# A change to a kernel

A Trainium2 kernel in raw Bass. Each change is traced through the code before it is run; then its result is given, and at the end why.

## The inputs

From the reference program:

~~~python
kernel_name = 'mk_conv_preact_d2_conv_nchw384_r2_e15f68'
~~~

The reference program's inputs, by name, type and shape:

~~~text
x: float32 [16, 192, 32, 32]
L0_conv_in_proj_w: float32 [844, 192]
L0_conv_conv_w: float32 [448, 1, 3, 3]
L0_conv_conv_b: float32 [448]
L0_conv_dt_bias: float32 [12]
L0_conv_A_log: float32 [12]
L0_conv_D: float32 [12]
L0_conv_norm_w: float32 [384]
L0_conv_norm_b: float32 [384]
L0_conv_out_proj_w: float32 [192, 384]
L1_conv_W_proj: float32 [416, 192]
L1_conv_b_proj: float32 [416]
L1_conv_A_log: float32 [192, 16]
L1_conv_D: float32 [192]
L1_conv_dt_bias: float32 [192]
L1_conv_W_out: float32 [192, 192]
L1_conv_b_out: float32 [192]
~~~

## The kernel

This version passes the check below. Parts that the changes do not touch are left out, as marked.

~~~python
from contextlib import ExitStack
import concourse.bass as bass
from concourse import mybir
ALU = mybir.AluOpType
ACT = mybir.ActivationFunctionType
F32 = mybir.dt.float32
BF16 = mybir.dt.bfloat16
AX_X = mybir.AxisListType.X
P = 128
B, C, H, W = 16, 192, 32, 32
L = H * W
Q = 128
NCH = L // Q
CB_ = C - P
GROUP = 6
NG = C // GROUP
GEPS = 1e-5
LEPS = 1e-5
DI = 384
NS = 32
NH = 12
HD = 32
XM = DI // P
CONVD = DI + 2 * NS
PROJ0 = 2 * DI + 2 * NS + NH
# ... lines 26 to 30 left out
PROJ1 = 2 * C + 2 * S1
DG = P // S1
NDG = C // DG
HALF = L // 2
CPH = HALF // Q
UNITS = 2 * NDG
SLOTS = UNITS
# ... lines 38 to 46 stand in the diff
TAIL_AT = 6
COL_DB, COL_D, COL_B, COL_C = C, 2 * P, 2 * C, 2 * C + P
WCOLS = 2 * C + 2 * P
PIECE = (0, 2)
MID = 1
P1_TILES = (("dA", 0), ("xdB", 0), ("xdB", 1), ("xA", 0), ("B", 0), ("C", 0), ("dA", 1), ("xA", 1), ("B", 1), ("C", 1))
# ... lines 53 to 59 left out
        self.sem, self.per_image = sem, per_image
    def at(self, n, k):
        return n * self.per_image + k
# ... lines 63 to 69 left out
def build(nc, scratch, x_d, inw_d, cw_d, cb_d, dtb_d, alog0_d, d0_d, nw_d, nb_d, outw_d,
          wp_d, bp_d, alog1_d, d1_d, dtb1_d, wo_d, bo_d, out_d):
    with ExitStack() as ctx:
        def sb(name, shape, dt=F32):
            return ctx.enter_context(nc.sbuf_tensor(name, shape, dt))
        def sem(name):
            return ctx.enter_context(nc.semaphore(name))
        def sig(name, per_image):
            return Signal(sem(name), per_image)
        bank = [ctx.enter_context(nc.psum_tensor(f"bank{i}", [P, 512], F32)) for i in range(8)]
# ... lines 80 to 85 stand in the diff
        P1_BANKS = (3, 4, 5, 6, 7, 0, 5, 6, 7, 5)
        ident = sb("ident", [P, P])
        identb = sb("identb", [P, P], BF16)
        upper = sb("upper", [P, P])
# ... lines 90 to 96 left out
        wt0b = sb("wt0b", [CB_, PROJ0])
        wo0 = sb("wo0", [P, XM, C])
        wt1a = sb("wt1a", [P, WCOLS])
        wt1b = sb("wt1b", [CB_ + 2, WCOLS])
# ... lines 101 to 112 stand in the diff
        d1c = sb("d1c", [P, 2])
        boc = sb("boc", [P, 2])
        xa = sb("xa", [P, L])
        xb = sb("xb", [CB_, L])
# ... lines 117 to 122 left out
        gd = sb("gd", [P, 2])
        gq = sb("gq", [P, 2])
        gv = sb("gv", [P, 2])
        gr = sb("gr", [P, 2])
# ... lines 127 to 133 stand in the diff
        dte = sb("dte", [P, NCH, NH])
        dtl = sb("dtl", [P, NCH, NH])
        dtu = sb("dtu", [P, NCH, NH])
        dt0 = sb("dt0", [P, NCH, NH])
# ... lines 138 to 143 left out
        xtok = sb("xtok", [P, 2, DI + NS])
        cbt = sb("cbt", [P, 2, Q])
        att = sb("att", [P, 2, NH, Q])
        xw = sb("xw", [P, 2, DI])
        state = sb("state", [NS, DI])
# ... lines 149 to 154 left out
        yzt = sb("yzt", [P, 2, XM, Q])
        x1a = [sb(f"x1a{p}", [P, L]) for p in range(2)]
        x1b = [sb(f"x1b{p}", [CB_, L]) for p in range(2)]
        xcm = [sb(f"xcm{p}", [P, 3, HALF]) for p in range(2)]
        brep = [sb(f"brep{p}", [P, L]) for p in range(2)]
        crep = [sb(f"crep{p}", [P, L]) for p in range(2)]
        delta = sb("delta", [P, 3, HALF])
        u1 = sb("u1", [P, 3, HALF])
        drep = sb("drep", [P, RING, HALF])
        urep = sb("urep", [P, RING, HALF])
        decay = sb("decay", [P, 2, HALF])
        hst = sb("hst", [P, 3, HALF])
# ... lines 167 to 174 stand in the diff
        s_const = sem("constants_made")
        s_pool = sem("pool_constants")
        s_wload = sem("weights_loaded")
        s_wps = sem("weight_transposed")
        s_wev = sem("weight_copied")
        s_prep = sem("weights_prepared")
# ... lines 181 to 184 left out
        gvar_ps = sig("gvar_ps", 2)
        gve_ready = sig("gve_ready", 2)
        grstd_ready = sig("grstd_ready", 2)
        xn_ready = sig("xn_ready", 4)
# ... lines 189 to 194 stand in the diff
        dtl_ready = sig("dtl_ready", 1)
        da_ready = sig("da_ready", 1)
        cs_ps = sig("cs_ps", 1)
        csum_ready = sig("csum_ready", 1)
# ... lines 199 to 239 left out
        decay_ready = sig("decay_ready", UNITS)
        scanned = sig("scanned", UNITS)
        carried = sig("carried", NDG)
        hc_ready = sig("hc_ready", UNITS)
# ... lines 244 to 252 stand in the diff
        dve_mid_steps = sig("dve_mid_steps", DVE_MID_STEPS)
        act_mid_steps = sig("act_mid_steps", ACT_MID_STEPS)
        block = ctx.enter_context(nc.Block())
        def bc(ap, shape):
            return ap.to_broadcast(shape)
        def chunk_at(s, stage):
            c, odd = divmod(s - SSD_AT - stage, 2)
# ... lines 260 to 268 left out
        nat0 = attv[:, 0:7 * C].rearrange("p (r c) -> p r c", c=C)
        nato = attv[:, 7 * C:11 * C].rearrange("p (r c) -> p r c", c=DI)
        natp = attv[:, 11 * C:15 * C].rearrange("p (r c) -> p r c", c=C)
        natw = y0[:, 0, :].rearrange("p (r c) -> p r c", c=C)
        jobs = []
        for r in range(7):
            n = min(P, PROJ0 - r * P)
            parts = [(0, n, r * P if r < 3 else ZD + (r - 3) * P)]
            if r == 6:
                parts = [(0, 2 * NS, ZD + DI), (2 * NS, NH, DI)]
            for c0, kn, dst in ((0, P, wt0a), (P, CB_, wt0b)):
                jobs.append((nat0[0:n, r, c0:c0 + kn], n, kn, [(dst[0:kn, d:d + w], s, w) for s, w, d in parts]))
        for r in range(2):
            n = P if r == 0 else CB_
            for m in range(XM):
                jobs.append((nato[0:n, r, m * P:(m + 1) * P], n, P, [(wo0[:, m, r * P:r * P + n], 0, n)]))
        for r in range(4):
            n = min(P, PROJ1 - r * P)
            for c0, kn, dst in ((0, P, wt1a), (P, CB_, wt1b)):
                outs = [(dst[0:kn, r * P:r * P + n], 0, n)]
                if r == 1:
                    outs = [(dst[0:kn, P:P + CB_], 0, CB_), (dst[0:kn, COL_D:COL_D + CB_], CB_, CB_)]
                if r == 2:
                    outs = [(dst[0:kn, COL_D + CB_:COL_D + P], 0, CB_), (dst[0:kn, COL_DB:COL_DB + CB_], CB_, CB_)]
                if r == 3:
                    outs = [(dst[0:kn, d:d + P].rearrange("p (n d) -> p n d", d=DG), s0, S1) for s0, d in ((0, COL_B), (S1, COL_C))]
                jobs.append((natp[0:n, r, c0:c0 + kn], n, kn, outs))
        for r in range(2):
            n = P if r == 0 else CB_
            for c0, kn, dst in ((0, P, wo1a), (P, CB_, wo1b)):
                outs = [(dst[k0:k0 + kn, r * P:r * P + n], 0, n) for k0 in ((0,) if kn == P else (0, CB_))]
# ... lines 300 to 306 left out
        def _(sp):
            n = [0]
            def load(dst, src):
                sp.dma_start(dst, src, allow_slow_non_contiguous=True).then_inc(s_wload, 16)
                n[0] += 1
            def load_x(k):
                sp.dma_start(xa[:, :], x_d[k, 0:P, :]).then_inc(x_loaded.sem, 16)
                sp.dma_start(xb[:, :], x_d[k, P:C, :]).then_inc(x_loaded.sem, 16)
# ... lines 315 to 318 left out
            load(nato[0:CB_, 1, :], outw_d[P:C, :])
# ... lines 320 to 322 left out
            load(natw[0:CB_, 1, :], wo_d[P:C, :])
            load(cw[:, 0:XM, :], cw_d[0:DI, :].rearrange("(m p) t -> p m t", p=P))
            load(cb[:, 0:XM], cb_d[0:DI].rearrange("(m p) -> p m", p=P))
            for h in range(2):
                load(cw[h * 2 * NS:(h + 1) * 2 * NS, XM, :], cw_d[DI:CONVD, :])
                load(cb[h * 2 * NS:(h + 1) * 2 * NS, XM:XM + 1], cb_d[DI:CONVD].rearrange("(p a) -> p a", a=1))
# ... lines 329 to 336 left out
            load(d1c[:, 0:1], d1_d[0:P].rearrange("(p a) -> p a", a=1))
            for h in range(2):
                load(d1c[h * CB_:(h + 1) * CB_, 1:2], d1_d[P:C].rearrange("(p a) -> p a", a=1))
            sp.wait_ge(s_const, 1)
            load(boc[:, 0:1], bo_d[0:P].rearrange("(p a) -> p a", a=1))
            load(boc[0:CB_, 1:2], bo_d[P:C].rearrange("(p a) -> p a", a=1))
            bp = bp_d.rearrange("(a n) -> a n", a=1)
            for d, s0, w in ((0, 0, C), (COL_D, C, P), (COL_DB, C + P, CB_)):
                load(wt1b[CB_:CB_ + 1, d:d + w], bp[:, s0:s0 + w])
            load(bbc[CB_:CB_ + 1, :], bp[:, 2 * C:2 * C + 2 * S1])
# ... lines 347 to 349 left out
            def keep(par, which, src, piece, done):
                if piece == MID:
                    for h in range(2):
                        sp.dma_start(scratch[par, which, P:C, h * HALF:(h + 1) * HALF],
                                     src[h * CB_:(h + 1) * CB_, MID, :]).then_inc(done.sem, 16)
                else:
                    h = piece // 2
                    sp.dma_start(scratch[par, which, 0:P, h * HALF:(h + 1) * HALF], src[:, piece, :]).then_inc(done.sem, 16)
            def read_repeated(b, i, par, prev):
                hf, g = i // NDG, i % NDG
                if i == 0:
                    sp.wait_ge(kept_first.sem, kept_first.at(b, 16 * 6))
                elif i >= RING or prev:
                    sp.wait_ge(scanned.sem, scanned.at(b, i - RING + 1))
                for which, (dst, read) in enumerate(((drep, delta_read), (urep, u_read))):
                    if which == 1 and i == NDG - 1:
                        sp.wait_ge(kept_second.sem, kept_second.at(b, 16 * 2))
                    src = scratch[par, which, g * DG:(g + 1) * DG, hf * HALF:(hf + 1) * HALF]
                    sp.dma_start(dst[:, i % RING, :], bc(src.unsqueeze(0), [S1, DG, HALF])).then_inc(read[i % RING].sem, 16)
# ... lines 369 to 375 stand in the diff
                        if s == MID_STORE_AT:
                            sp.wait_ge(delta_ready.sem, delta_ready.at(b, 2))
                            keep(par, 0, delta, 2, kept_second)
                            sp.wait_ge(u1_second.sem, u1_second.at(b, 1))
                            keep(par, 1, u1, 2, kept_second)
                        read_repeated(b, s, par, end)
                    if load_next and s == PRE_AT + RING:
                        sp.wait_ge(x1_ready.sem, x1_ready.at(b + 1, 2 * NCH))
                        load_x(b + 2)
                if first:
                    sp.wait_ge(delta_ready.sem, delta_ready.at(b + 1, 1))
                    for piece in (0, MID):
                        keep(1 - par, 0, delta, piece, kept_first)
                    sp.wait_ge(u1_first.sem, u1_first.at(b + 1, 1))
                    for piece in (0, MID):
# ... lines 391 to 393 left out
            with sp.Fori(0, (B - 4) // 2) as i:
# ... lines 395 to 400 left out
            sp.wait_ge(stored.sem, B * 32)
        @block.gpsimd
        def _(pool):
# ... lines 404 to 409 left out
            nc.gpsimd.memset(boc[:, :], 0.0).then_inc(s_const, 1)
            pool.wait_ge(s_const, 1)
            made_before(nc.gpsimd.memset(xnb[CB_:CB_ + 2, :], 1.0))
            for t in (ident, identb, maskneg):
# ... lines 414 to 418 left out
            for t in cpad + [bcpad]:
                made_before(nc.gpsimd.memset(t[:, :, :], 0.0))
            for t in (ident, identb):
# ... lines 422 to 436 left out
            pool.wait_ge(s_prep, PREPS)
# ... lines 438 to 440 left out
            def scaled_x(n, c):
# ... lines 442 to 446 left out
                nc.gpsimd.tensor_tensor(xw[:, c % 2, :].rearrange("p (h d) -> p h d", d=HD),
                                        xtok[:, c % 2, 0:DI].rearrange("p (h d) -> p h d", d=HD),
                                        bc(wend[:, c, :].unsqueeze(2), [P, NH, HD]), ALU.mult).then_inc(xw_ready.sem, 1)
            def attention(n, c, h0, h1):
# ... lines 451 to 453 left out
                nc.gpsimd.tensor_tensor(a, a, bc(cbt[:, c % 2, :].unsqueeze(1), [P, h1 - h0, Q]),
                                        ALU.mult).then_inc(att_ready.sem, 1)
# ... lines 456 to 475 left out
            def second_half(n, s, par):
                if s == 4:
                    pool.wait_ge(delta_ready.sem, delta_ready.at(n, 2))
                    nc.gpsimd.tensor_tensor(u1[:, 2, :], delta[:, 2, :], xcm[par][:, 2, :], ALU.mult).then_inc(u1_second.sem, 1)
            def states_by_c(n, i, par, prev):
# ... lines 481 to 488 left out
                nc.gpsimd.tensor_tensor(hc[:, i % 2, :], hst[:, i % 3, :], crep[par][:, hf * HALF:(hf + 1) * HALF],
                                        ALU.mult).then_inc(hc_ready.sem, 1)
            def run(b, par, scan, end, first):
                for s in range(SLOTS if scan or first else 2):
# ... lines 493 to 499 left out
                    if first:
# ... lines 501 to 503 left out
        def _(act):
            nc.scalar.preload_act_table_set(EXP_LN)
            for j, (_, n, kn, outs) in enumerate(jobs):
                act.wait_ge(s_wps, j + 1)
                for dst, s, w in outs:
                    src = bank[j % 8][0:kn, s:s + w]
                    if len(dst.shape) == 3:
                        src = bc(src.unsqueeze(2), [kn, w, DG])
                    nc.scalar.copy(dst, src).then_inc(s_wev, 1)
            act.wait_ge(s_wload, 16 * NLOADS)
            for s0, d in ((0, COL_B), (S1, COL_C)):
                nc.scalar.copy(wt1b[CB_:CB_ + 1, d:d + P].rearrange("p (n d) -> p n d", d=DG),
# ... lines 516 to 518 left out
            act.wait_ge(s_prep, PREPS)
            def copy_fill(n, k):
                ps = bank[FILL_BANKS[k % 3]]
                act.wait_ge(fill_ps.sem, fill_ps.at(n, k + 1))
                if k == 6:
                    ins = nc.scalar.copy(dtx[:, :, :].rearrange("p c h -> p (c h)"), ps[:, 0:NCH * NH])
                elif k == 4:
                    ins = nc.scalar.copy(bcpad[:, 1:17, 1:W + 1], ps[:, :].rearrange("p (r w) -> p r w", w=W))
                elif k == 5:
                    nc.scalar.copy(bcpad[0:64, 17, 1:W + 1], ps[0:64, 0:W])
                    ins = nc.scalar.copy(bcpad[64:P, 0, 1:W + 1], ps[64:P, 0:W])
                else:
                    m, h = FILL_TILES[k]
                    ins = nc.scalar.copy(cpad[m][:, 1 + 16 * h:17 + 16 * h, 1:W + 1],
                                         ps[:, :].rearrange("p (r w) -> p r w", w=W))
                ins.then_inc(fill_copied.sem, 1)
            def exp_rows(n, c, r):
# ... lines 536 to 540 left out
                for k in range(HPB):
                    h = HPB * r + k
                    ins = nc.scalar.activation(att[:, c % 2, h, :], bank[ROW_BANKS[r]][:, k * Q:(k + 1) * Q], ACT.Exp,
                                               bias=ncs[:, c, h:h + 1])
                ins.then_inc(row_exp.sem, 1)
            def first_block(n, s, step, par, last, again):
                for k, at in enumerate(FILL_AT):
                    if s == at + 1:
                        copy_fill(n, k)
                if s == 10:
                    act.wait_ge(dtx_ready.sem, dtx_ready.at(n, 1))
                    step(nc.scalar.activation(dte[:, :, :], dtx[:, :, :], ACT.Abs))
                    nc.scalar.activation(dte[:, :, :], dte[:, :, :], ACT.Exp, scale=-1.0).then_inc(dte_ready.sem, 1)
                    act.wait_ge(dte_ready.sem, dte_ready.at(n, 1))
                    nc.scalar.activation(dtl[:, :, :], dte[:, :, :], ACT.Ln, bias=1.0).then_inc(dtl_ready.sem, 1)
                if s == 12:
                    act.wait_ge(csum_ready.sem, csum_ready.at(n, 1))
# ... lines 558 to 576 stand in the diff
                    if c >= 2:
                        act.wait_ge(o0_ps.sem, o0_ps.at(n, c - 1))
                    for m in range(XM):
                        ins = nc.scalar.activation(yzt[:, c % 2, m, :], bank[B_CBT][:, (m + 1) * Q:(m + 2) * Q],
                                                   ACT.Identity, bias=nbc[:, m:m + 1], scale=nwc[:, m:m + 1])
# ... lines 582 to 587 left out
                if c >= 0:
# ... lines 589 to 593 left out
                    nc.scalar.copy(xtok[:, c % 2, :], bank[B_XY][:, 0:DI + NS]).then_inc(xt_copied.sem, 1)
                    act.wait_ge(cb_ps.sem, cb_ps.at(n, c + 1))
                    if c >= 2:
                        act.wait_ge(att_ready.sem, att_ready.at(n, 2 * (c - 1)))
                    nc.scalar.copy(cbt[:, c % 2, :], bank[B_CBT][:, 0:Q]).then_inc(cbt_copied.sem, 1)
                for k in range(EARLY):
                    if s == PRE_AT + P1_AT[k] + 1:
# ... lines 601 to 612 stand in the diff
                if what == "xdB":
                    rows_h = slice(h * CB_, (h + 1) * CB_)
                    nc.scalar.copy(xcm[par][rows_h, MID, :], ps[0:CB_, :])
                    nc.scalar.copy(delta[rows_h, MID, :], ps[CB_:P, :]).then_inc(p1_copied.sem, 1)
                else:
                    dst = {"dA": delta[:, PIECE[h], :], "xA": xcm[par][:, PIECE[h], :],
                           "B": brep[par][:, h * HALF:(h + 1) * HALF], "C": crep[par][:, h * HALF:(h + 1) * HALF]}[what]
                    nc.scalar.copy(dst, ps[:, :]).then_inc(p1_copied.sem, 1)
            def softplus_parts(n, h, step):
                cc = slice(0, 2) if h == 0 else slice(2, 3)
# ... lines 623 to 627 left out
                nc.scalar.activation(sp_l[:, cc, :], sp_e[:, cc, :], ACT.Ln, bias=1.0).then_inc(spl_ready.sem, 1)
# ... lines 629 to 637 left out
            def copy_y(n, q, prev):
                hf, k = q // YQ, q % YQ
                act.wait_ge(y_sum_ps.sem, y_sum_ps.at(n, YG * (q + 1)))
                if q == 0 and prev:
                    act.wait_ge(y1t_ps.sem, y1t_ps.at(n - 1, NCH))
                nc.scalar.copy(y1[:, CPH * hf:CPH * (hf + 1), k * YG * DG:(k + 1) * YG * DG],
                               bank[B_YSUM][:, 0:CPH * YG * DG].rearrange("p (c d) -> p c d", d=YG * DG)).then_inc(y1_copied.sem, 1)
            def run(b, par, scan, end, first):
                step = Steps(act, act_steps, b + 1)
                mid_step = Steps(act, act_mid_steps, b)
                for s in range(SLOTS if scan or first else TAIL_AT + NCH + 1):
                    if scan:
                        second_half(b, s, par, mid_step)
                    if first:
                        first_block(b + 1, s, step, 1 - par, scan, end)
                    if scan:
                        read = delta_read[s % RING]
                        act.wait_ge(read.sem, read.at(b, 16 * (s // RING + 1)))
                        if s >= 2 or end:
# ... lines 657 to 660 left out
                        if 2 <= s < NDG + 2:
                            act.wait_ge(scanned.sem, scanned.at(b, s - 1))
                            nc.scalar.copy(carry[:, s - 2:s - 1], hst[:, (s - 2) % 3, HALF - 1:HALF]).then_inc(carried.sem, 1)
                        for q in range(2 * YQ - 1):
                            if s == YG * (q + 1) + 2:
                                copy_y(b, q, end)
# ... lines 667 to 672 stand in the diff
        def _(dve):
# ... lines 674 to 682 stand in the diff
            def channel_stats(t, k, n, h):
                return nc.vector.bn_stats(st[0:n, k, h, :], t[:, h * HALF:(h + 1) * HALF])
            def channel_moments():
                nc.vector.memset(spare[:, :], 0.0)
                nc.vector.bn_aggr(mv[:, 0, :], st[:, 0, :, :].rearrange("p a s -> p (a s)")).then_inc(stats_ready.sem, 1)
                nc.vector.bn_aggr(mv[0:CB_, 1, :], st[0:CB_, 1, :, :].rearrange("p a s -> p (a s)")).then_inc(stats_ready.sem, 1)
            def group_deviation(n, g, step):
                dve.wait_ge(gmean_ps.sem, gmean_ps.at(n, g + 1))
                step(nc.vector.tensor_scalar(gm[:, :], bank[3][:, 0:2], 1.0 / GROUP, None, ALU.mult))
                step(nc.vector.tensor_tensor(gd[:, :], mv[:, :, 0], gm[:, :], ALU.subtract))
                step(nc.vector.tensor_tensor(gd[:, :], gd[:, :], gd[:, :], ALU.mult))
                nc.vector.tensor_tensor(gq[:, :], gd[:, :], mv[:, :, 1], ALU.add).then_inc(gdev_ready.sem, 1)
            def group_variance(n, g):
                dve.wait_ge(gvar_ps.sem, gvar_ps.at(n, g + 1))
                nc.vector.tensor_scalar(gv[:, :], bank[4][:, 0:2], 1.0 / GROUP, GEPS, ALU.mult, ALU.add).then_inc(gve_ready.sem, 1)
            def normalise_groups(n, g, ta, tb):
                dve.wait_ge(grstd_ready.sem, grstd_ready.at(n, g + 1))
                nc.vector.tensor_scalar(xna[:, :], ta, gm[:, 0:1], gr[:, 0:1], ALU.subtract, ALU.mult).then_inc(xn_ready.sem, 1)
                nc.vector.tensor_scalar(xnb[0:CB_, :], tb, gm[0:CB_, 1:2], gr[0:CB_, 1:2],
                                        ALU.subtract, ALU.mult).then_inc(xn_ready.sem, 1)
# ... lines 703 to 714 stand in the diff
                    ins = nc.vector.scalar_tensor_tensor(accv, win, cw[:, m, t:t + 1], accv, ALU.mult, ALU.add)
                if t < 8:
                    step(ins)
                else:
                    ins.then_inc(conv_done.sem, 1)
            def softplus(v, e, l, u, out, step):
                step(nc.vector.tensor_scalar(u, e, 1.0, None, ALU.add))
                step(nc.vector.scalar_tensor_tensor(u, u, -1.0, e, ALU.add, ALU.subtract))
                step(nc.vector.tensor_tensor(u, l, u, ALU.subtract))
                return nc.vector.scalar_tensor_tensor(out, v, 0.0, u, ALU.max, ALU.add)
            def carry_state(n, c, step):
                sv = state[:, :].rearrange("p (h d) -> p h d", d=HD)
                dve.wait_ge(state_ps.sem, state_ps.at(n, c + 1))
                if c == 0:
                    nc.vector.tensor_copy(state[:, :], bank[B_STATE][0:NS, 0:DI]).then_inc(state_ready.sem, 1)
                    return
                step(nc.vector.tensor_tensor(sv, sv, bc(cexp[0:NS, 1, c, :].unsqueeze(2), [NS, NH, HD]), ALU.mult))
                nc.vector.tensor_tensor(state[:, :], state[:, :], bank[B_STATE][0:NS, 0:DI], ALU.add).then_inc(state_ready.sem, 1)
            def from_state(n, c):
                dve.wait_ge(inter_ps.sem, inter_ps.at(n, c))
                nc.vector.tensor_tensor(yint[:, c % 2, :].rearrange("p (h d) -> p h d", d=HD),
                                        bank[B_STATE][:, 0:DI].rearrange("p (h d) -> p h d", d=HD),
                                        bc(cexp[:, 0, c, :].unsqueeze(2), [P, NH, HD]), ALU.mult).then_inc(yint_ready.sem, 1)
            def chunk_output(n, c, step):
# ... lines 739 to 743 left out
                else:
                    dve.wait_ge(yint_ready.sem, yint_ready.at(n, c))
                    ins = nc.vector.tensor_tensor(y0[:, c % 2, :], yint[:, c % 2, :], bank[B_XY][:, 0:DI], ALU.add)
# ... lines 747 to 751 left out
                nc.vector.tensor_scalar(lve[:, c % 2:c % 2 + 1], lmv[:, c % 2, 1:2], LEPS, None, ALU.add).then_inc(lve_ready.sem, 1)
            def normalise(n, c):
                dve.wait_ge(lrs_ready.sem, lrs_ready.at(n, c + 1))
                nc.vector.tensor_scalar(y0[:, c % 2, :], y0[:, c % 2, :], lmv[:, c % 2, 0:1], lrs[:, c % 2:c % 2 + 1],
                                        ALU.subtract, ALU.mult).then_inc(ynorm_ready.sem, 1)
            def gate(n, c):
# ... lines 758 to 760 left out
                nc.vector.tensor_tensor(yz, yz, bank[B_GATE][:, 0:DI], ALU.mult).then_inc(gated.sem, 1)
            def residual(n, c, par):
                dve.wait_ge(o0_ps.sem, o0_ps.at(n, c + 1))
                t = slice(c * Q, (c + 1) * Q)
                nc.vector.tensor_tensor(x1a[par][:, t], bank[B_OUT][:, 0:Q], xa[:, t], ALU.add).then_inc(x1_ready.sem, 1)
                nc.vector.tensor_tensor(x1b[par][:, t], bank[B_OUT][0:CB_, Q:2 * Q], xb[:, t], ALU.add).then_inc(x1_ready.sem, 1)
            def first_block_soon(n, s, step, par, last, again):
# ... lines 768 to 775 left out
                if s == 9:
                    dve.wait_ge(fill_copied.sem, fill_copied.at(n, 7))
                    nc.vector.tensor_tensor(dtx[:, :, :], dtx[:, :, :], bc(dtb[:, :].unsqueeze(1), [P, NCH, NH]),
                                            ALU.add).then_inc(dtx_ready.sem, 1)
                if s == 11:
                    dve.wait_ge(dtl_ready.sem, dtl_ready.at(n, 1))
                    step(softplus(dtx[:, :, :], dte[:, :, :], dtl[:, :, :], dtu[:, :, :], dt0[:, :, :], step))
                    nc.vector.tensor_tensor(da0[:, :, :], dt0[:, :, :], bc(aneg0[:, :].unsqueeze(1), [P, NCH, NH]),
                                            ALU.mult).then_inc(da_ready.sem, 1)
# ... lines 785 to 790 left out
                if s == 13:
# ... lines 792 to 794 left out
                    nc.vector.tensor_tensor(wend[:, :, :], wend[:, :, :], dt0[:, :, :], ALU.mult).then_inc(wend_ready.sem, 1)
# ... lines 796 to 819 left out
                if s == PRE_AT + 4:
                    normalise_groups(n, 1, x1a[par][:, :], x1b[par][:, :])
            def first_block_later(n, s, step, par, again):
# ... lines 823 to 829 left out
                if 0 <= s - CONV_AT < len(TAPS):
                    for k in range(sum(TAPS[:s - CONV_AT]), sum(TAPS[:s - CONV_AT + 1])):
                        conv_tap(n, k, step)
                c = chunk_at(s, SSD_LAST)
                if c in (CPH - 1, NCH - 1):
                    h = c // CPH
                    dve.wait_ge(x1_ready.sem, x1_ready.at(n, 2 * (c + 1)))
                    channel_stats(x1a[par], 0, P, h)
                    ins = channel_stats(x1b[par], 1, CB_, h)
# ... lines 839 to 843 left out
                if s == PRE_AT + 8:
                    dve.wait_ge(delta_ready.sem, delta_ready.at(n, 1))
                    dve.wait_ge(p1_copied.sem, p1_copied.at(n, 4))
                    nc.vector.tensor_tensor(u1[:, 0:2, :], delta[:, 0:2, :], xcm[par][:, 0:2, :], ALU.mult).then_inc(u1_first.sem, 1)
            def softplus_piece(n, h, step):
                cc = slice(0, 2) if h == 0 else slice(2, 3)
# ... lines 850 to 852 left out
            def inputs(b, i, par):
# ... lines 854 to 861 left out
                nc.vector.tensor_tensor(w, w, brep[par][:, hf * HALF:(hf + 1) * HALF], ALU.mult).then_inc(w_made.sem, 1)
            def scan_unit(n, i, prev):
# ... lines 864 to 867 left out
                    dve.wait_ge(hc_ready.sem, hc_ready.at(n, i - 2))
                    if 3 <= i < NDG + 3:
                        dve.wait_ge(carried.sem, carried.at(n, i - 2))
                if hf:
# ... lines 872 to 895 stand in the diff
                for s in range(SLOTS if scan or first else TAIL_AT + NCH + 1):
                    if first:
                        first_block_soon(b + 1, s, step, 1 - par, scan, end)
                    if s == 0:
                        if end:
                            scan_unit(b - 1, UNITS - 1, False)
                    elif scan:
                        scan_unit(b, s - 1, end)
                    if scan:
# ... lines 905 to 914 stand in the diff
            passes(dve, run)
        @block.tensor
        def _(pe):
            pe.wait_ge(s_const, 2)
            pe.wait_ge(s_wload, 16 * NLOADS)
            for j, (src, n, kn, outs) in enumerate(jobs):
                if j >= 8:
                    pe.wait_ge(s_wev, copies[j - 8])
                nc.tensor.transpose(bank[j % 8][0:kn, 0:n], src, ident[0:n, 0:n]).then_inc(s_wps, 1)
            pe.wait_ge(s_prep, PREPS)
            pe.wait_ge(s_wev, copies[-1] + 2)
            def mm(out, lhsT, rhs, start, stop):
                return nc.tensor.matmul(out, lhsT, rhs, start=start, stop=stop, skip_group_check=True)
            def group_sum(out, stats):
                for m in range(2):
                    mm(out[:, m:m + 1], ga[:, m * P:(m + 1) * P], stats[0], True, False)
                    ins = mm(out[:, m:m + 1], gb[:, m * P:(m + 1) * P], stats[1], False, True)
# ... lines 932 to 938 left out
            def fill(n, k):
# ... lines 940 to 942 left out
                if k >= 3:
                    pe.wait_ge(fill_copied.sem, fill_copied.at(n, k - 2))
                if k == 6:
                    for c in range(NCH):
                        t = slice(c * Q, (c + 1) * Q)
                        o = ps[:, c * NH:(c + 1) * NH]
                        mm(o, xna[:, t], wt0a[:, DI:ZD], True, False)
                        ins = mm(o, xnb[0:CB_, t], wt0b[:, DI:ZD], False, True)
                elif k in (4, 5):
                    w0 = ZD + DI
                    for h, (t0, w) in enumerate(((0, HALF), (HALF, HALF)) if k == 4 else ((HALF, W), (HALF - W, W))):
                        o = ps[64 * h:64 * (h + 1), 0:w]
                        mm(o, wt0a[:, w0:w0 + 2 * NS], xna[:, t0:t0 + w], True, False)
                        ins = mm(o, wt0b[:, w0:w0 + 2 * NS], xnb[0:CB_, t0:t0 + w], False, True)
                else:
                    m, h = FILL_TILES[k]
                    w0 = ZD + m * P
                    t = slice(h * HALF, (h + 1) * HALF)
                    mm(ps[:, :], wt0a[:, w0:w0 + P], xna[:, t], True, False)
                    ins = mm(ps[:, :], wt0b[:, w0:w0 + P], xnb[0:CB_, t], False, True)
                ins.then_inc(fill_ps.sem, 1)
            def rows(n, c, r):
                ps = bank[ROW_BANKS[r]]
                for k in range(HPB):
                    h = HPB * r + k
                    nc.tensor.matmul(ps[:, k * Q:(k + 1) * Q], bc(csum[:, 0, c, h:h + 1], [P, P]), ident[:, :],
                                     start=(k == 0), stop=False, is_transpose=True, skip_group_check=True)
                mm(ps[:, :].rearrange("p (h q) -> p h q", q=Q), identb[:, :],
                   bc(maskneg[:, :].unsqueeze(1), [P, HPB, Q]), False, True).then_inc(row_ps.sem, 1)
            def transposed_x(n, c):
                t = slice(c * Q, (c + 1) * Q)
                if c == CPH:
                    pe.wait_ge(silu_done.sem, silu_done.at(n, 2 * XM + 4))
# ... lines 976 to 979 left out
                nc.tensor.transpose(bank[B_XY][:, DI:DI + NS], bs[:, t], ident[0:NS, 0:NS]).then_inc(xt_ps.sem, 1)
            def b_by_c(n, c):
# ... lines 982 to 986 left out
                mm(bank[B_CBT][:, 0:Q], bs[:, t], cs_[:, t], True, True).then_inc(cb_ps.sem, 1)
            def own_state(n, c):
# ... lines 989 to 991 left out
                mm(bank[B_STATE][0:NS, 0:DI], xtok[:, c % 2, DI:DI + NS], xw[:, c % 2, :], True, True).then_inc(state_ps.sem, 1)
            def from_state(n, c):
                pe.wait_ge(state_ready.sem, state_ready.at(n, c))
                mm(bank[B_STATE][:, 0:DI], cs_[:, c * Q:(c + 1) * Q], state[:, :], True, True).then_inc(inter_ps.sem, 1)
            def chunk_output(n, c):
                t = slice(c * Q, (c + 1) * Q)
# ... lines 998 to 1001 left out
                for m in range(XM):
                    mm(bank[B_XY][:, m * P:(m + 1) * P], xs[m][:, t], diagd[:, m, :], m == 0, False)
                pe.wait_ge(att_ready.sem, att_ready.at(n, 2 * (c + 1)))
                for h in range(NH):
                    ins = mm(bank[B_XY][:, h * HD:(h + 1) * HD], att[:, c % 2, h, :],
                             xtok[:, c % 2, h * HD:(h + 1) * HD], False, h == NH - 1)
                ins.then_inc(y_ps.sem, 1)
            def transposed_y(n, c):
# ... lines 1010 to 1014 left out
                for m in range(XM):
                    ins = nc.tensor.transpose(bank[B_CBT][:, (m + 1) * Q:(m + 2) * Q],
                                              y0[:, c % 2, m * P:(m + 1) * P], ident[:, :])
                ins.then_inc(yt_ps.sem, 1)
            def gate(n, c):
                t = slice(c * Q, (c + 1) * Q)
                if c >= 1:
                    pe.wait_ge(gated.sem, gated.at(n, c))
                for m in range(XM):
                    o = bank[B_GATE][:, m * Q:(m + 1) * Q]
                    mm(o, wt0a[:, m * P:(m + 1) * P], xna[:, t], True, False)
                    ins = mm(o, wt0b[:, m * P:(m + 1) * P], xnb[0:CB_, t], False, True)
                ins.then_inc(z_ps.sem, 1)
            def projected(n, c):
# ... lines 1029 to 1031 left out
                for m, w in enumerate((P, CB_)):
                    for j in range(XM):
                        ins = mm(bank[B_OUT][0:w, m * Q:(m + 1) * Q], wo0[:, j, m * P:m * P + w], yzt[:, c % 2, j, :],
                                 j == 0, j == XM - 1)
                ins.then_inc(o0_ps.sem, 1)
            def first_block(n, s, again):
# ... lines 1038 to 1040 left out
                    group_means(n, 0)
                if s == 2:
                    group_variances(n, 0)
                for k, at in enumerate(FILL_AT):
                    if s == at:
# ... lines 1046 to 1051 stand in the diff
                    w = NCH * NH
                    mm(bank[B_CSUM][:, 0:w], upper[:, :], da0[:, :, :].rearrange("p c h -> p (c h)"), True, True)
                    mm(bank[B_CSUM][:, w:2 * w], ones[:, :], da0[:, :, :].rearrange("p c h -> p (c h)"), True, True).then_inc(cs_ps.sem, 1)
                c = chunk_at(s, 0)
                if c >= 0:
                    if c == 0:
                        pe.wait_ge(silu_done.sem, silu_done.at(n, XM + 4))
# ... lines 1059 to 1089 left out
            def project(n, k):
                what, h = P1_TILES[k]
                o = bank[P1_BANKS[k]]
                c0 = {"xA": 0, "xdB": P, "dA": COL_D, "B": COL_B, "C": COL_C}[what]
                t = slice(h * HALF, (h + 1) * HALF)
                mm(o[:, :], wt1a[:, c0:c0 + P], xna[:, t], True, False)
                mm(o[:, :], wt1b[:, c0:c0 + P], xnb[:, t], False, True).then_inc(p1_ps.sem, 1)
# ... lines 1097 to 1106 left out
            def sum_states(n, i, prev):
# ... lines 1108 to 1115 left out
                for c in range(CPH):
                    o = c * YG * DG + g * DG
                    ins = mm(bank[B_YSUM][:, o:o + DG], hc[:, i % 2, c * Q:(c + 1) * Q], sel[:, :], True, True)
                ins.then_inc(y_sum_ps.sem, 1)
            def run(b, par, scan, end, first):
                for s in range(SLOTS if scan or first else TAIL_AT + NCH + 1):
                    if s < 3:
                        if end:
                            sum_states(b - 1, UNITS - 3 + s, False)
                    elif scan:
                        sum_states(b, s - 3, end)
                    if end:
                        k = s - TAIL_AT
                        if k == 0:
                            pe.wait_ge(y1_copied.sem, y1_copied.at(b - 1, 2 * YQ))
# ... lines 1131 to 1149 stand in the diff
                    if first:
                        first_block(b + 1, s, end if scan else None)
# ... lines 1152 to 1164 stand in the diff
        ("L0_conv_D", (NH,)), ("L0_conv_norm_w", (DI,)), ("L0_conv_norm_b", (DI,)),
        ("L0_conv_out_proj_w", (C, DI)), ("L1_conv_W_proj", (PROJ1, C)), ("L1_conv_b_proj", (PROJ1,)),
        ("L1_conv_A_log", (C, S1)), ("L1_conv_D", (C,)), ("L1_conv_dt_bias", (C,)),
        ("L1_conv_W_out", (C, C)), ("L1_conv_b_out", (C,))]
def kernel(**inputs):
# ... lines 1170 to 1179 left out
    args.append(nc.dram_tensor("out_0_dram", (B, C, L), _mybir.dt.float32, kind="ExternalOutput").ap())
    scratch = nc.dram_tensor("scratch", (2, 2, C, L), _mybir.dt.float32, kind="Internal").ap()
    build(nc, scratch, *args)
    r = _run(nc, [arrays], core_ids=[0])
    return r.results[0]["out_0_dram"].reshape(B, C, H, W)
~~~

## The check

Each version is built for the chip and then run in the instruction-level simulator with its race detector on. The run must end, and the outputs must be finite and agree with the reference within bounds. A version can fail by a data race, a semaphore race, a deadlock, NaN or inf, wrong values, a read of memory that it has not written, or a refusal by the build. The simulator fills memory that was never written with NaN and refuses most reads of bytes that still belong to an earlier tile.

## Change 1, to the kernel above

~~~diff
--- before.py
+++ after.py
@@ -38,9 +38,10 @@
 FILLS = 9
 FILL_AT = (4, 4, 5, 5, 6, 6, 7, 9, 9)
 CONV_AT = 6
-TAPS = (5, 5, 5, 5, 5, 5, 5, 3, 6, 3, 3, 3, 3, 3, 3, 1)
-CONV_GROUPS = ((0, 0), (1, 0), (3, 0), (2, 0), (0, 1), (1, 1), (2, 1))
-SSD_AT = 15
+TAPS = (4, 4, 5, 5, 5, 4, 6, 5, 3, 3, 3, 3, 4)
+CONV_GROUPS = ((0, 0), (1, 0), (2, 0), (0, 1), (1, 1), (2, 1))
+BC_TAPS = {9: (0, 5), 10: (5, 9)}
+SSD_AT = 14
 SSD_LAST = 9
 PRE_AT = SSD_AT + 2 * (NCH - 1) + SSD_LAST
 P1_AT = (4, 4, 5, 5, 6, 7)
@@ -80,6 +81,7 @@
         B_GATE, B_OUT, B_YSUM = 0, 1, 2
         B_XY, B_CBT, B_STATE = 3, 4, 5
         B_YT = 0
+        B_BC = 6
         FILL_BANKS = (3, 4, 5)
         B_CSUM = 3
         ROW_BANKS = (6, 6, 7)
@@ -101,12 +103,15 @@
         bbc = sb("bbc", [CB_ + 1, 2 * S1])
         wo1a = sb("wo1a", [P, C])
         wo1b = sb("wo1b", [P, C])
+        wod1a = sb("wod1a", [P, C])
+        wod1b = sb("wod1b", [P, C])
         cw = sb("cw", [P, XM + 1, 9])
         cb = sb("cb", [P, XM + 1])
         dtb = sb("dtb", [P, NH])
         aneg0 = sb("aneg0", [P, NH])
         dcol = sb("dcol", [P, XM])
         diagd = sb("diagd", [P, XM, P])
+        diagbc = sb("diagbc", [P, 9, P])
         nwc = sb("nwc", [P, XM])
         nbc = sb("nbc", [P, XM])
         aneg1 = sb("aneg1", [P, NDG])
@@ -127,7 +132,6 @@
         cpad = [sb(f"cpad{m}", [P, H + 2, W + 2]) for m in range(XM)]
         bcpad = sb("bcpad", [P, H // 2 + 2, W + 2])
         xs = [sb(f"xs{m}", [P, L]) for m in range(XM)]
-        bcacc = sb("bcacc", [P, HALF])
         bs = sb("bs", [NS, L])
         cs_ = sb("cs_", [NS, L])
         dtx = sb("dtx", [P, NCH, NH])
@@ -167,8 +171,8 @@
         carry = sb("carry", [P, NDG])
         hc = sb("hc", [P, 2, HALF])
         y1 = sb("y1", [P, NCH, C])
-        y1ta = sb("y1ta", [P, 2, Q])
-        y1tb = sb("y1tb", [P, 2, Q])
+        y1ta = xw[:, 0, 0:2 * Q].rearrange("p (k q) -> p k q", q=Q)
+        y1tb = xw[:, 1, 0:2 * Q].rearrange("p (k q) -> p k q", q=Q)
         attv = att[:, :, :, :].rearrange("p a h q -> p (a h q)")
         sp_e = attv[:, 0:3 * HALF].rearrange("p (c d) -> p c d", d=HALF)
         sp_l = attv[:, 3 * HALF:6 * HALF].rearrange("p (c d) -> p c d", d=HALF)
@@ -189,6 +193,7 @@
         fill_ps = sig("fill_ps", FILLS)
         fill_copied = sig("fill_copied", FILLS)
         conv_done = sig("conv_done", len(CONV_GROUPS))
+        bc_ps = sig("bc_ps", 1)
         silu_done = sig("silu_done", 2 * XM + 4)
         dtx_ready = sig("dtx_ready", 1)
         dte_ready = sig("dte_ready", 1)
@@ -244,9 +249,9 @@
         y_sum_ps = sig("y_sum_ps", UNITS)
         y1_copied = sig("y1_copied", 2 * YQ)
         y1t_ps = sig("y1t_ps", NCH)
-        y1t_made = sig("y1t_made", NCH)
+        y1t_copied = sig("y1t_copied", NCH)
         o1_ps = sig("o1_ps", NCH)
-        out_ready = sig("out_ready", 2 * NCH)
+        out_ready = sig("out_ready", NCH)
         stored = sig("stored", 32)
         dve_steps = sig("dve_steps", DVE_STEPS)
         act_steps = sig("act_steps", ACT_STEPS)
@@ -369,7 +374,7 @@
             def traffic(b, par, scan, end, first, load_next):
                 for s in range(SLOTS):
                     if end and s == TAIL_AT + NCH + RING:
-                        sp.wait_ge(out_ready.sem, out_ready.at(b - 1, 2 * NCH))
+                        sp.wait_ge(out_ready.sem, out_ready.at(b - 1, NCH))
                         sp.dma_start(out_d[b - 1, 0:P, :], x1a[1 - par][:, :]).then_inc(stored.sem, 16)
                         sp.dma_start(out_d[b - 1, P:C, :], x1b[1 - par][:, :]).then_inc(stored.sem, 16)
                     if scan:
@@ -558,19 +563,6 @@
                     nc.scalar.activation(lndt[:, :, :], lndt[:, :, :], ACT.Ln).then_inc(lndt_ready.sem, 1)
                     nc.scalar.activation(cexp[:, :, :, :], csum[:, :, :, :], ACT.Exp).then_inc(cexp_ready.sem, 1)
                     nc.scalar.activation(wend[:, :, :], wend[:, :, :], ACT.Exp).then_inc(wexp_ready.sem, 1)
-                if s in SILU_AT:
-                    half = SILU_AT.index(s)
-                    act.wait_ge(conv_done.sem, conv_done.at(n, (4, 7)[half]))
-                    for m in range(XM):
-                        v = xs[m][:, half * HALF:(half + 1) * HALF]
-                        nc.scalar.activation(v, v, ACT.Silu, bias=cb[:, m:m + 1]).then_inc(silu_done.sem, 1)
-                    if half == 0:
-                        for h in range(2):
-                            for k, dst in enumerate((bs, cs_)):
-                                r = 64 * h + NS * k
-                                nc.scalar.activation(dst[:, h * HALF:(h + 1) * HALF], bcacc[r:r + NS, :], ACT.Silu,
-                                                     bias=cb[r:r + NS, XM:XM + 1]).then_inc(silu_done.sem, 1)
-                    nc.scalar.preload_act_table_set(EXP_LN)
                 c = chunk_at(s, 6)
                 if c >= 0:
                     act.wait_ge(yt_ps.sem, yt_ps.at(n, c + 1))
@@ -601,12 +593,27 @@
                         copy_projected(n, k, par, last, again)
                 if s == PRE_AT + 6:
                     softplus_parts(n, 0, step)
+            def silu(n, s):
+                if s in SILU_AT:
+                    half = SILU_AT.index(s)
+                    act.wait_ge(conv_done.sem, conv_done.at(n, XM * (half + 1)))
+                    for m in range(XM):
+                        v = xs[m][:, half * HALF:(half + 1) * HALF]
+                        nc.scalar.activation(v, v, ACT.Silu, bias=cb[:, m:m + 1]).then_inc(silu_done.sem, 1)
+                    if half == 0:
+                        act.wait_ge(bc_ps.sem, bc_ps.at(n, 1))
+                        for h in range(2):
+                            for k, dst in enumerate((bs, cs_)):
+                                r = 64 * h + NS * k
+                                nc.scalar.activation(dst[:, h * HALF:(h + 1) * HALF], bank[B_BC][r:r + NS, :], ACT.Silu,
+                                                     bias=cb[r:r + NS, XM:XM + 1]).then_inc(silu_done.sem, 1)
+                    nc.scalar.preload_act_table_set(EXP_LN)
             def copy_projected(n, k, par, last, again):
                 act.wait_ge(p1_ps.sem, p1_ps.at(n, k + 1))
                 if k == 0 and last:
                     act.wait_ge(kept_second.sem, kept_second.at(n - 1, 16 * 2))
                 if k == 0 and again:
-                    act.wait_ge(y1t_made.sem, y1t_made.at(n - 2, NCH))
+                    act.wait_ge(y1t_copied.sem, y1t_copied.at(n - 2, NCH))
                     act.wait_ge(hc_ready.sem, hc_ready.at(n - 2, UNITS))
                 what, h = P1_TILES[k]
                 ps = bank[P1_BANKS[k]]
@@ -667,6 +674,23 @@
                     if end:
                         if s == 2:
                             copy_y(b - 1, 2 * YQ - 1, False)
+                        k = s - TAIL_AT
+                        if 0 <= k < NCH:
+                            h = k // CPH
+                            r = slice(h * CB_, (h + 1) * CB_)
+                            act.wait_ge(y1t_ps.sem, y1t_ps.at(b - 1, k + 1))
+                            if k >= 2:
+                                act.wait_ge(o1_ps.sem, o1_ps.at(b - 1, k - 1))
+                            nc.scalar.copy(y1ta[:, k % 2, :], bank[B_YT][:, 0:Q])
+                            nc.scalar.copy(y1tb[r, k % 2, :], bank[B_YT][r, Q:2 * Q]).then_inc(y1t_copied.sem, 1)
+                        if 1 <= k <= NCH:
+                            act.wait_ge(o1_ps.sem, o1_ps.at(b - 1, k))
+                            t = slice((k - 1) * Q, k * Q)
+                            nc.scalar.activation(x1a[1 - par][:, t], bank[B_OUT][:, 0:Q], ACT.Identity, bias=boc[:, 0:1])
+                            nc.scalar.activation(x1b[1 - par][:, t], bank[B_OUT][0:CB_, Q:2 * Q], ACT.Identity,
+                                                 bias=boc[0:CB_, 1:2]).then_inc(out_ready.sem, 1)
+                    if first:
+                        silu(b + 1, s)
                 assert not first or step.done == ACT_STEPS, step.done
             passes(act, run)
         @block.vector
@@ -674,9 +698,13 @@
             dve.wait_ge(s_const, 2)
             nc.vector.tensor_reduce(sel[:, :], ident[:, :].rearrange("p (n d) -> p d n", d=DG), AX_X, ALU.add).then_inc(s_prep, 1)
             dve.wait_ge(s_wload, 16 * NLOADS)
+            for t in range(9):
+                nc.vector.tensor_scalar(diagbc[:, t, :], ident[:, :], cw[:, XM, t:t + 1], None, ALU.mult).then_inc(s_prep, 1)
             for m in range(XM):
                 nc.vector.tensor_scalar(diagd[:, m, :], ident[:, :], dcol[:, m:m + 1], None, ALU.mult).then_inc(s_prep, 1)
             dve.wait_ge(s_wev, copies[-1] + 4)
+            nc.vector.tensor_scalar(wod1a[:, :], wo1a[:, :], d1c[:, 0:1], None, ALU.mult).then_inc(s_prep, 1)
+            nc.vector.tensor_scalar(wod1b[:, :], wo1b[:, :], d1c[:, 1:2], None, ALU.mult).then_inc(s_prep, 1)
             nc.vector.tensor_scalar(aneg0[:, :], aneg0[:, :], -1.0, None, ALU.mult).then_inc(s_prep, 1)
             nc.vector.tensor_scalar(aneg1[:, :], aneg1[:, :], -1.0, None, ALU.mult).then_inc(s_prep, 1)
             dve.wait_ge(s_prep, PREPS)
@@ -703,12 +731,11 @@
             def conv_tap(n, k, step):
                 o, t = k // 9, k % 9
                 m, h = CONV_GROUPS[o]
-                image, acc = (cpad[m], xs[m][:, h * HALF:(h + 1) * HALF]) if m < XM else (bcpad, bcacc[:, :])
-                if t == 0:
-                    dve.wait_ge(fill_copied.sem, fill_copied.at(n, (2, 4, 6, 9)[min(o, 3)]))
+                if t == 0 and h == 0:
+                    dve.wait_ge(fill_copied.sem, fill_copied.at(n, (2, 4, 9)[m]))
                 r0 = h * H // 2 + t // 3
-                accv = acc.rearrange("p (r w) -> p r w", w=W)
-                win = image[:, r0:r0 + H // 2, t % 3:t % 3 + W]
+                accv = xs[m][:, h * HALF:(h + 1) * HALF].rearrange("p (r w) -> p r w", w=W)
+                win = cpad[m][:, r0:r0 + H // 2, t % 3:t % 3 + W]
                 if t == 0:
                     ins = nc.vector.tensor_scalar(accv, win, cw[:, m, 0:1], None, ALU.mult)
                 else:
@@ -872,24 +899,6 @@
                     dve.wait_ge(carried.sem, carried.at(n, g + 1))
                 nc.vector.tensor_tensor_scan(hst[:, i % 3, :], decay[:, i % 2, :], urep[:, i % RING, :],
                                              carry[:, g:g + 1] if hf else 0.0, ALU.mult, ALU.add).then_inc(scanned.sem, 1)
-            def with_skip(n, k, par):
-                h = k // CPH
-                t = slice((k % CPH) * Q, (k % CPH + 1) * Q)
-                r = slice(h * CB_, (h + 1) * CB_)
-                dve.wait_ge(y1t_ps.sem, y1t_ps.at(n, k + 1))
-                if k >= 2:
-                    dve.wait_ge(o1_ps.sem, o1_ps.at(n, k - 1))
-                nc.vector.scalar_tensor_tensor(y1ta[:, k % 2, :], xcm[par][:, PIECE[h], t], d1c[:, 0:1],
-                                               bank[B_YT][:, 0:Q], ALU.mult, ALU.add)
-                nc.vector.scalar_tensor_tensor(y1tb[r, k % 2, :], xcm[par][r, MID, t], d1c[r, 1:2],
-                                               bank[B_YT][r, Q:2 * Q], ALU.mult, ALU.add).then_inc(y1t_made.sem, 1)
-            def finish(n, k, par):
-                dve.wait_ge(o1_ps.sem, o1_ps.at(n, k + 1))
-                t = slice(k * Q, (k + 1) * Q)
-                nc.vector.scalar_tensor_tensor(x1a[par][:, t], bank[B_OUT][:, 0:Q], boc[:, 0:1], x1a[par][:, t],
-                                               ALU.add, ALU.add).then_inc(out_ready.sem, 1)
-                nc.vector.scalar_tensor_tensor(x1b[par][:, t], bank[B_OUT][0:CB_, Q:2 * Q], boc[0:CB_, 1:2], x1b[par][:, t],
-                                               ALU.add, ALU.add).then_inc(out_ready.sem, 1)
             def run(b, par, scan, end, first):
                 step = Steps(dve, dve_steps, b + 1)
                 mid_step = Steps(dve, dve_mid_steps, b)
@@ -905,10 +914,6 @@
                         inputs(b, s, par)
                         if s == 3:
                             softplus_piece(b, 1, mid_step)
-                    if end and 0 <= s - TAIL_AT < NCH:
-                        with_skip(b - 1, s - TAIL_AT, 1 - par)
-                    if end and 0 <= s - TAIL_AT - 1 < NCH:
-                        finish(b - 1, s - TAIL_AT - 1, 1 - par)
                     if first:
                         first_block_later(b + 1, s, step, 1 - par, end)
                 assert not first or step.done == DVE_STEPS, step.done
@@ -1046,6 +1051,15 @@
                         if k == 0 and again is not None:
                             pe.wait_ge(p1_copied.sem, p1_copied.at(n - 1, 10))
                         fill(n, k)
+                if s in BC_TAPS:
+                    k0, k1 = BC_TAPS[s]
+                    if k0 == 0:
+                        pe.wait_ge(fill_copied.sem, fill_copied.at(n, 6))
+                    for k in range(k0, k1):
+                        ins = mm(bank[B_BC][:, :].rearrange("p (r w) -> p r w", w=W), diagbc[:, k, :],
+                                 bcpad[:, k // 3:k // 3 + H // 2, k % 3:k % 3 + W], k == 0, k == 8)
+                    if k1 == 9:
+                        ins.then_inc(bc_ps.sem, 1)
                 if s == 11:
                     pe.wait_ge(da_ready.sem, da_ready.at(n, 1))
                     pe.wait_ge(fill_copied.sem, fill_copied.at(n, FILLS))
@@ -1131,19 +1145,25 @@
                         if 0 <= k < NCH:
                             h = k // CPH
                             if k >= 1:
-                                pe.wait_ge(y1t_made.sem, y1t_made.at(b - 1, k))
+                                pe.wait_ge(y1t_copied.sem, y1t_copied.at(b - 1, k))
                             nc.tensor.transpose(bank[B_YT][:, 0:P], y1[:, k, 0:P], ident[:, :])
                             mm(bank[B_YT][h * CB_:(h + 1) * CB_, Q:2 * Q], y1[:, k, P:C], ident[:, :], True, True).then_inc(y1t_ps.sem, 1)
                         if 1 <= k <= NCH:
                             h = (k - 1) // CPH
-                            pe.wait_ge(y1t_made.sem, y1t_made.at(b - 1, k))
+                            pe.wait_ge(y1t_copied.sem, y1t_copied.at(b - 1, k))
                             if k >= 2:
-                                pe.wait_ge(out_ready.sem, out_ready.at(b - 1, 2 * (k - 1)))
+                                pe.wait_ge(out_ready.sem, out_ready.at(b - 1, k - 1))
+                            r = slice(h * CB_, (h + 1) * CB_)
+                            t = slice((k - 1) % CPH * Q, ((k - 1) % CPH + 1) * Q)
+                            tt = slice((k - 1) * Q, k * Q)
                             for m, w in enumerate((P, CB_)):
                                 o = bank[B_OUT][0:w, m * Q:(m + 1) * Q]
-                                mm(o, wo1a[:, m * P:m * P + w], y1ta[:, (k - 1) % 2, :], True, False)
-                                ins = mm(o, wo1b[h * CB_:(h + 1) * CB_, m * P:m * P + w],
-                                         y1tb[h * CB_:(h + 1) * CB_, (k - 1) % 2, :], False, True)
+                                c = slice(m * P, m * P + w)
+                                mm(o, ident[0:w, 0:w], (x1a, x1b)[m][1 - par][:, tt], True, False)
+                                mm(o, wod1a[:, c], xcm[1 - par][:, PIECE[h], t], False, False)
+                                mm(o, wod1b[r, c], xcm[1 - par][r, MID, t], False, False)
+                                mm(o, wo1a[:, c], y1ta[:, (k - 1) % 2, :], False, False)
+                                ins = mm(o, wo1b[r, c], y1tb[r, (k - 1) % 2, :], False, True)
                             ins.then_inc(o1_ps.sem, 1)
                     if scan:
                         second_half(b, s)
@@ -1152,13 +1172,13 @@
             passes(pe, run)
 EXP_LN = "natural_log_exp_and_others"
 NLOADS = 57
-PREPS = 6
-DVE_STEPS = 95
+PREPS = 17
+DVE_STEPS = 87
 ACT_STEPS = 2
 DVE_MID_STEPS = 3
 ACT_MID_STEPS = 1
 FILL_TILES = {0: (0, 0), 1: (0, 1), 2: (1, 0), 3: (1, 1), 7: (2, 0), 8: (2, 1)}
-SILU_AT = (14, 22)
+SILU_AT = (12, 19)
 TINY = 1.1754944e-38
 _INS = [("x", (B, C, L)), ("L0_conv_in_proj_w", (PROJ0, C)), ("L0_conv_conv_w", (CONVD, 9)),
         ("L0_conv_conv_b", (CONVD,)), ("L0_conv_dt_bias", (NH,)), ("L0_conv_A_log", (NH,)),
~~~

### Trace

1. Hunks in order.
- Constants: `TAPS` has 13 entries, `CONV_GROUPS` six, `BC_TAPS` is new, and `SSD_AT` goes 15 to 14, so `PRE_AT` = 14+14+9 = 37.
- `B_BC = 6`, shared with `ROW_BANKS` and `P1_BANKS`.
- New SBUF `wod1a`, `wod1b`, `diagbc`; `bcacc` is removed; `y1ta`/`y1tb` become views of `xw`.
- New `bc_ps`; `y1t_made` becomes `y1t_copied`; `out_ready` has 8 counts per image.
- SP store waits for `NCH`.
- ACT: silu moves to the slot's end and reads bank 6; ACT takes over the tail copies and the output.
- DVE: prep products added; `with_skip` and `finish` removed; conv waits changed.
- PE: nine BC taps, and a five-matmul output group.
- `PREPS` 17, `DVE_STEPS` 87, `SILU_AT` (12, 19).

2. Tap counts. 4+4+5+5+5+4+6+5+3+3+3+3+4 = 54 = 6*9. Cumulative sums are 4, 8, 13, 18, 23, 27, 33, 38, 41, 44, 47, 50, 54. From slot 6, tap 26 falls in slot 11 and tap 53 in slot 18. Silu slots 12 and 19 follow with `XM * (half + 1)` = 3 and 6, and the first three groups are all h=0. Stepped taps drop from 7*8 to 6*8, and 95-8 = 87.

3. Preparation. Increments: `sel` 1, `diagbc` 9, `diagd` 3, `wod1` 2, `aneg` 2, total 17. The `diagbc` inputs are covered by `dve.wait_ge(s_const, 2)` and the `s_wload` wait. `wod1a`/`wod1b` follow `dve.wait_ge(s_wev, copies[-1] + 4)`, and `wo1b` is filled in both halves (`for k0 in ... (0, CB_)`), as is `d1c[:, 1:2]`. PE waits for `PREPS` before use.

4. Are conv inputs filled? `(2, 4, 9)[m]`: m=0 needs fills 0,1; m=1 fills 2,3; m=2 fills 7,8. Group (2,0) starts at tap 18, in slot 10. ACT copies fills 7 and 8 at the start of its slot 10, before its `dtx_ready` wait; PE issues them in slot 9. There is no cycle: PE's slot-9 waits need ACT slot 8 or earlier. h=1 groups come after h=0 of the same m, which already waited on both tiles.

5. BC on PE. Slot 9 waits `fill_copied` 6, covering k=4 and 5, both halves of `bcpad`. Tap 0 has start, tap 8 stop; the moving view is 16*32 = 512 columns into one bank, against a 128x128 stationary diagonal. Row `k//3` reaches at most 2+16 = 18 of 18, column 2+32 = 34 of 34. `start` clears bank 6 only at tap 0; between slots 9 and 10 PE's printed writes go to banks 0 to 5.

Was bank 6 free before? In slot 4 `pe.wait_ge(p1_copied.sem, p1_copied.at(n - 1, 10))` covers every earlier P1 tile. For the first image the weight copies were awaited.

Could `rows` overwrite bank 6 before silu reads it? Chunk 0 begins in slot 14 with `pe.wait_ge(silu_done.sem, silu_done.at(n, XM + 4))`, = 7 = 3+4, after all four bank-6 reads. The call site of `rows` is left out, but it belongs to a chunk, at slot 14 or later.

The next image's writes to `bcpad` wait for `fill_ps`, which PE signals after the old BC taps; the Trainium skill's TensorE page says matmuls complete in program order.

6. Tail by hand. Slot 6 (k=0): PE transposes; ACT waits `y1t_ps` 1, copies into slot 0, `y1t_copied` 1. Slot 7 (k=1): PE waits 1, transposes chunk 1, then does output 0; ACT copies chunk 1 into slot 1, waits `o1_ps` 1, writes `x1a`, `out_ready` 1. Slot 9 (k=3): PE waits `y1t_copied` 3 (ACT slot 8) and `out_ready` 2 (ACT slot 8); ACT waits `o1_ps` 2 before reusing slot 1. Slot 14 (k=8): PE waits `y1t_copied` 8 and `out_ready` 7; ACT makes `out_ready` 8. Each wait is met by an earlier slot or an earlier line of the same slot, so nothing hangs. SP's `NCH` matches.

7. Aliased `xw`: does Pool overwrite `y1ta` early? Views use 256 of 384 columns. Image b+1's chunk 0 has its transposes on PE in slot 14, after the k=8 output matmuls in PE order, and `xtok` is copied by ACT after that. `scaled_x` reads `xtok`; its wait lines are left out, but that input existed before and only this copy produces it. In the other direction, PE's `own_state` reads of image b precede the `y1t_ps` that ACT awaits, and Pool writes precede those reads or the `hc` work the tail depends on.

8. `xcm` is now read by PE. `copy_projected` waits `y1t_copied`, which comes before the last output matmul: is that too weak? It first waits `p1_ps`, issued by PE after those matmuls, and ACT itself passed `o1_ps` 8. Ordered.

9. `x1a`/`x1b`. PE reads them through `ident`, and ACT rewrites the same columns after `o1_ps`, so the write follows the read. The residual of image b+1 writes the same buffers from slot 23, with SP's store still to protect against; that wait is left out. ACT's own writes are ordered before `o0_ps`, because PE's projection needs `yzt`, written by ACT in slot 20 or later, and ScalarE is strict FIFO. Bank 1 reuse closes the same way.

10. Output arithmetic: x1 + wo·(y + D·x) + bias. `wod1` folds D into rows, `PIECE[h]`, `MID` and `r` pick the half. This equals the old sum. The m=1 start clears bits in bank 1, but m=0 has finished.

For h=1, `wo1b[64:128]` is followed by `ident[0:64]` in the same bank: different row tiles? The PSUM page reports collisions between row tiles of one tiling mode. Here the widths are 128 and 64 columns, so the modes differ; a residual doubt only.

11. ACT operands: Identity with a [P,1] bias and PSUM reads at 32-aligned partitions are legal. Silu is still followed by `preload_act_table_set(EXP_LN)`.

12. Space: +6144 bytes, -2048 for `bcacc`, -2048 for the two y1t buffers: net +2048 per partition. The total cannot be formed because declarations are left out.

13. Weighing. No fault was reached. The riskiest new access is ACT's `y1ta` inside `xw`, closed by PE order: slot 14's output matmuls precede the transposes that feed `scaled_x`. Doubts left are the unprinted space total and the row-tile succession. The forecast is a pass.

Verdict before the run: it passes the check (chance of passing: 80 in 100).

### Result

The version failed with a data race.

~~~text
PsumBankConflict: PSUM bank conflict (core 0): PE WRITE(bank1) and the earlier PE WRITE(bank1) both use PSUM bank 1, partitions 0-31, and nothing orders them: the earlier instruction is PE instruction #1365 and engine PE is only synchronized with PE instructions through #1349. PSUM collision: two Tensor Engine matmuls from different row tiles (stationary operands at SBUF partitions 0 and 64, tiling mode 64x64) write the same PSUM bank quadrant (partitions 0-63 and 0-63) without ordering. The PE array runs different row tiles of one tiling mode concurrently; on trn2 this is NRT error 1004 (PSUM_COLLISION) at 4 or more fp32 columns per matmul and silently wrong sums at 1-2 columns.
Prior Instruction I-11285 :  PE Matmult out=[dt.float32@bank1_set+128:[[512, 64], [1, 128]]] in=[dt.float32@x1b0_set+512:[[1024, 64], [1, 128]], dt.float32@ident_set:[[128, 64], [1, 64]]] start_tensor_calc=True stop_tensor_calc=False tile_size=(64, 64) tile_position=(0, 0) 
Current Instruction I-11287 :  PE Matmult out=[dt.float32@bank1_set+128:[[512, 64], [1, 128]]] in=[dt.float32@xcm0_set+98816:[[1536, 64], [1, 128]], dt.float32@wod1b_set+12416:[[192, 64], [1, 64]]] start_tensor_calc=False stop_tensor_calc=False tile_size=(64, 64) tile_position=(64, 0) 
~~~

## Trying a fix

Both writers are the m = 1 output group of a chunk with h = 1. The added `mm(o, ident[0:w, 0:w], ...)` has K = 64 from partition 0: I-11285, tile size 64x64 at (0, 0). Two matmuls later the added `wod1b[r, c]`, with `r` = 64:128, is I-11287, 64x64 at (64, 0), on the same columns of bank 1. `wod1a` between them is a queue neighbour, not a wait; PE is synchronized only through #1349, before #1365. Step 10 compared the neighbouring groups' different modes and missed this pair inside one group. The repair can make PE await the identity matmul's completion before the second row tile. A semaphore on that matmul does so and leaves the sum whole. With h = 0 all 64-row tiles start at 0; for m = 0 the identity spans 128 rows; across chunks `out_ready` orders them.

~~~diff
--- before.py
+++ after.py
@@ -252,4 +252,5 @@
         y1t_copied = sig("y1t_copied", NCH)
         o1_ps = sig("o1_ps", NCH)
+        xres_ps = sig("xres_ps", CPH)
         out_ready = sig("out_ready", NCH)
         stored = sig("stored", 32)
@@ -1160,5 +1161,8 @@
                                 o = bank[B_OUT][0:w, m * Q:(m + 1) * Q]
                                 c = slice(m * P, m * P + w)
-                                mm(o, ident[0:w, 0:w], (x1a, x1b)[m][1 - par][:, tt], True, False)
+                                ins = mm(o, ident[0:w, 0:w], (x1a, x1b)[m][1 - par][:, tt], True, False)
+                                if h == 1 and m == 1:
+                                    ins.then_inc(xres_ps.sem, 1)
+                                    pe.wait_ge(xres_ps.sem, xres_ps.at(b - 1, k - CPH))
                                 mm(o, wod1a[:, c], xcm[1 - par][:, PIECE[h], t], False, False)
                                 mm(o, wod1b[r, c], xcm[1 - par][r, MID, t], False, False)
~~~

The wait orders both `wod1b` and `wo1b` after the only matmul on the other 64x64 row tile. Counts: k = 5 to 8 gives 1 to 4, matching `CPH` per image, and PE awaits an instruction it has already issued, so it cannot hang. The run got past the build, so SBUF space is settled; one semaphore more is a small risk. What remains is a later hidden race, in the left-out residual or `rows` waits, or a wrong value. A pass is likely. Chance of passing: 80 in 100.

The patched version passed the check.

The pass fits the cause: with PE's wait on `xres_ps` between the identity matmul and `wod1b`, the conflict is gone and no later fault shows, although the patched version was not run on a chip. The patch cures the fault with a real completion wait and keeps the change. The m = 1 `wod1a` matmul also waits, which this conflict does not require. The printed lines show no second place to mend.

## Why change 1 failed

Different row tiles of one tiling mode may not write one PSUM bank and quadrant unordered, and PE's queue order does not order them. The rule comes from the message and from the Trainium skill's PSUM page, which reports error 1004 on silicon; this triple, with a full-height matmul between, was not run there. Before change 1, `wo1b[r, c]` was the group's only half-height matmul, and DVE added the residual.

The trace in hindsight. Step 10 stopped too early. It asked the right question, "different row tiles?", but only of m = 0's `wo1b` followed by m = 1's identity. For that pair its answer, "Here the widths are 128 and 64 columns, so the modes differ", is true. It did not compare the matmuls inside the m = 1 pass, where `c = slice(m * P, m * P + w)` gives `wod1b` the same 64 columns as `ident[0:w, 0:w]`. Writing out start row, rows and columns per matmul for m = 1, h = 1 would have shown the two tiles.

Step 6 ran k = 0, 1, 3 and 8 for semaphores but never set down tile positions for h = 1. Step 13 then said "No fault was reached" and kept "the row-tile succession" as a doubt, although the pair was reachable from the printed code. Step 10's remark that m = 0 has finished its matmuls before m = 1's start holds in the patched version too, which keeps the loop order.

To carry over. When a change adds a matmul with 64 or fewer stationary rows, list the stationary start row, row count and column count of every matmul that writes the same PSUM bank, in each loop case. Two row tiles of the same size at different rows writing one bank quadrant need a completion wait or an explicit drain between them, even on the same engine; the wait may be direct, as with `xres_ps`, or run through another engine, as with `out_ready`.
